# A change to a kernel

A Trainium2 kernel in raw Bass. Each change is traced through the code before it is run; then its result is given, and at the end why.

## The inputs

From the reference program:

~~~python
kernel_name = 'mk_audio_tower_d1_tok_audfeat1024_r4_fa134e'
~~~

The reference program's inputs, by name, type and shape:

~~~text
x: float32 [4, 512, 256]
L0_tok_general_token: float32 [1, 1, 256]
L0_tok_W_qkv: float32 [256, 768]
L0_tok_b_qkv: float32 [768]
L0_tok_W_proj: float32 [256, 256]
L0_tok_b_proj: float32 [256]
L0_tok_ln_g: float32 [256]
L0_tok_ln_b: float32 [256]
L0_attn_pos: float32 [511, 1, 256]
L0_attn_in_proj_weight: float32 [768, 256]
L0_attn_in_proj_bias: float32 [768]
L0_attn_pos_proj_weight: float32 [256, 256]
L0_attn_pos_proj_bias: float32 [256]
L0_attn_out_proj_weight: float32 [256, 256]
L0_attn_out_proj_bias: float32 [256]
L0_attn_r_w_bias: float32 [16, 16]
L0_attn_r_r_bias: float32 [16, 16]
L0_ffn_gate_w: float32 [32, 256]
L0_ffn_gate_bias: float32 [32]
L0_ffn_expert_gate: float32 [32, 128, 256]
L0_ffn_expert_up: float32 [32, 128, 256]
L0_ffn_expert_down: float32 [32, 256, 128]
L0_ffn_shared_gate: float32 [256, 256]
L0_ffn_shared_up: float32 [256, 256]
L0_ffn_shared_down: float32 [256, 256]
~~~

## The kernel

This version passes the check below. Parts that the changes do not touch are left out, as marked.

~~~python
from contextlib import ExitStack
import numpy as np
import concourse.bass as bass
from concourse import mybir
F32 = mybir.dt.float32
F32R = mybir.dt.float32r
ALU = mybir.AluOpType
ACT = mybir.ActivationFunctionType
AX_X = mybir.AxisListType.X
B, N, C, H = 4, 512, 256, 16
HD = C // H
L = N + 1
LP = 516
HALF = LP // 2
KC = C // 128
# ... lines 16 to 18 left out
CH = 103
QSIZE = [CH] * 4 + [LP - 4 * CH]
KSIZE = [CH] * 4 + [L - 4 * CH]
PAIRS = H // 2
# ... lines 23 to 29 left out
INNER = 128
UNITS = 4
# ... lines 32 to 36 left out
WU = 3 * KC * INNER
RING = 6
def f32(ap):
    return ap.bitcast(F32)
# ... lines 41 to 49 left out
def token_attention(nc, d, h0, early, early_loaded):
    with ExitStack() as ctx:
        def sb(name, shape, dt=F32):
            return ctx.enter_context(nc.sbuf_tensor("a_" + name, shape, dt))
        def sem(name):
            return ctx.enter_context(nc.semaphore("a_" + name))
        x = sb("x", [128, KC, B, LP])
        w_qk = early[:, 0:KC * 2 * PAIRS * 128].rearrange("p (k i n) -> p k i n", k=KC, i=2)
        w_v = sb("w_v", [128, KC, C])
        w_proj = sb("w_proj", [128, KC, C])
        cols = sb("cols", [128, 64])
        rows = sb("rows", [128, 2, C])
        ident = sb("ident", [128, 128])
        mean_all = sb("mean_all", [128, 128])
        B_QK, CB_QK, MASK, B_P, LN_G, LN_B, GT = 0, 16, 32, 34, 36, 38, 40
        whi = sb("whi", [128, KC, 2, PAIRS * 128], F32R)
        wlo = sb("wlo", [128, KC, 2, PAIRS * 128], F32R)
        vhi = sb("vhi", [128, KC, C], F32R)
# ... lines 68 to 81 left out
        ctok = sb("ctok", [CH, NCH, C])
        ctxt = sb("ctxt", [128, NCH, KC, CH])
        g = sb("g", [128, 32])
# ... lines 85 to 90 stand in the diff
        w_high = sem("w_high")
        w_low = sem("w_low")
        x_high = sem("x_high")
# ... lines 94 to 111 left out
        PRO = halves("P", 0, range(4)) + halves("M", 0, range(20)) + halves("N", 0, range(2))
# ... lines 113 to 143 left out
                pe.wait_ge(freed[u.slot], u.n)
        def span(half):
            return slice(half * HALF, half * HALF + HALF)
# ... lines 147 to 160 stand in the diff
                pool.wait_ge(k_zeroed, 1)
                nc.gpsimd.memset(f32(k_op[0:64, 1]), 0.0).then_inc(k_zeroed, 1)
                pool.wait_ge(k_zeroed, 2)
# ... lines 164 to 166 left out
            def _(pe):
                gp = ps_o[:, 0, :]
                pe.wait_ge(loaded, LOADED)
                for j in range(KC):
                    for k in range(KC):
                        m = nc.tensor.matmul(gp[:, j:j + 1], w_proj[:, k, 128 * j:128 * j + 128],
                                             cols[:, GT + k:GT + k + 1], start=k == 0, stop=k == KC - 1)
                m.then_inc(gt_pe, 1)
                pe.wait_ge(gt_dve, 1)
                for k in range(KC):
                    m = nc.tensor.matmul(gp[:, 2:3], mean_all[:], g[:, k:k + 1], start=k == 0, stop=k == KC - 1)
                m.then_inc(gt_pe, 1)
                pe.wait_ge(gt_dve, 3)
                for k in range(KC):
                    m = nc.tensor.matmul(gp[:, 3:4], mean_all[:], g[:, 4 + k:5 + k], start=k == 0, stop=k == KC - 1)
                m.then_inc(gt_pe, 1)
                def project(u, pair, qk, half):
                    fill_wait(pe, u)
                    c0 = pair * 128
                    split_matmul(nc, u.tile[:, 0:HALF],
                                 [(whi[:, k, qk, c0:c0 + 128], wlo[:, k, qk, c0:c0 + 128]) for k in range(KC)],
                                 [(xhi[:, k, span(half)], xlo[:, k, span(half)])
                                  for k in range(KC)]).then_inc(filled[u.slot], 1)
                def values(u, c):
                    fill_wait(pe, u)
                    ks = slice(c * CH, c * CH + KSIZE[c])
                    split_matmul(nc, u.tile[0:KSIZE[c], 0:C],
                                 [(xhi[:, k, ks], xlo[:, k, ks]) for k in range(KC)],
                                 [(vhi[:, k, :], vlo[:, k, :]) for k in range(KC)]).then_inc(filled[u.slot], 1)
# ... lines 196 to 203 left out
                def turn_max(u, pl, half):
                    fill_wait(pe, u)
                    for c in range(NCH):
                        lo, hi = c * CH, c * CH + QSIZE[c]
                        a, z = max(lo, half * HALF), min(hi, half * HALF + HALF)
                        if a < z:
                            m = nc.tensor.matmul(u.tile[:, a - half * HALF:z - half * HALF],
                                                 mcols[0:QSIZE[c], pl, c, :], ident[0:QSIZE[c], a - lo:z - lo],
# ... lines 212 to 219 left out
                def weigh_values(grp, c, piece, b, s, last):
                    half, quarter = piece // 2, piece % 2
                    a, z = quarter * (HALF // 2 + 1), HALF // 2 + 1 if quarter == 0 else HALF
                    for j in range(4):
                        consumed(pe, use("T", s, 4 * c + j, half, b, last))
                        m = nc.tensor.matmul(ps_o[32 * j:32 * j + 32, half, a:z],
                                             vaug[0:KSIZE[c], c, 4 * grp + j, :],
# ... lines 227 to 234 stand in the diff
                    for half in range(2):
                        project(pro("P", i, half), i // 2, i % 2, half)
                for i in range(4):
# ... lines 238 to 243 left out
                for i in range(2):
                    for half in range(2):
                        project(pro("N", i, half), 2, i, half)
                def batch(b, last):
                    for s in range(1, 5):
# ... lines 249 to 291 left out
                        for half, (c0, c1) in enumerate(((0, 4), (4, NCH))):
                            u = use("S", s, 0, half, b, last)
                            fill_wait(pe, u)
                            for c in range(c0, c1):
                                at = (c - c0) * 128
                                m = nc.tensor.transpose(u.tile[0:CH, at:at + 128], osb[:, c * CH:c * CH + CH], ident[:])
                            m.then_inc(filled[u.slot], 1)
                    pe.wait_ge(ctx_ready, b * 4 + 5)
                    for i, (c0, c1) in enumerate(TURNS):
                        u = use("C", 4, i, 0, b, last)
                        fill_wait(pe, u)
                        for c in range(c0, c1):
                            for k in range(KC):
                                at = ((c - c0) * KC + k) * 128
                                m = nc.tensor.transpose(u.tile[:, at:at + CH], ctok[:, c, k * 128:k * 128 + 128],
                                                        ident[0:CH, 0:CH])
                        m.then_inc(filled[u.slot], 1)
                    for i, (c0, c1) in enumerate(TURNS):
                        consumed(pe, use("C", 4, i, 0, b, last))
                        for c in range(c0, c1):
                            u = use("O", 4, c, 0, b, last)
                            fill_wait(pe, u)
                            for k in range(KC):
                                m = nc.tensor.matmul(u.tile[0:CH, 0:C], ctxt[:, c, k, :], w_proj[:, k, :],
                                                     start=k == 0, stop=k == KC - 1)
                            m.then_inc(filled[u.slot], 1)
                with pe.Fori(0, B - 1) as b:
                    batch(b, False)
                batch(B - 1, True)
# ... lines 321 to 331 stand in the diff
                def high_part(u, pair, qk):
                    act.wait_ge(filled[u.slot], u.n + 1)
                    cb = CB_QK + qk * PAIRS + pair
                    nc.scalar.activation(part[:, u.slot, :], u.tile[:, 0:HALF],
                                         ACT.Identity, bias=cols[:, cb:cb + 1],
                                         scale=cols[:, MASK + qk:MASK + qk + 1]).then_inc(part_ready, 1)
                act.wait_ge(gt_dve, 10)
# ... lines 339 to 342 left out
                for i in range(2):
                    for half in range(2):
                        high_part(pro("N", i, half), 2, i)
                def batch(b, last):
                    for s in range(1, 5):
# ... lines 348 to 362 left out
                        nc.scalar.activation(osb[:].rearrange("p (h n) -> p h n", h=2), ps_o[:, :, 0:HALF],
                                             ACT.Copy).then_inc(o_copied, 1)
# ... lines 365 to 368 left out
                    for i, (c0, c1) in enumerate(TURNS):
                        u = use("C", 4, i, 0, b, last)
                        act.wait_ge(filled[u.slot], u.n + 1)
# ... lines 372 to 377 stand in the diff
            @block.vector
            def _(dve):
                gp = ps_o[:, 0, :]
                def c_(i, n=1):
                    return cols[:, i:i + n]
                dve.sem_inc(ctx_ready, 1)
                dve.wait_ge(gt_pe, 1)
                nc.vector.tensor_tensor(g[:, 0:2], gp[:, 0:2], c_(B_P, 2), ALU.add).then_inc(gt_dve, 1)
                dve.wait_ge(gt_pe, 2)
                dve.wait_ge(gt_dve, 1)
                nc.vector.tensor_scalar(g[:, 2:4], g[:, 0:2], gp[:, 2:3], None, ALU.subtract).then_inc(gt_dve, 1)
                dve.wait_ge(gt_dve, 2)
                nc.vector.tensor_tensor(g[:, 4:6], g[:, 2:4], g[:, 2:4], ALU.mult).then_inc(gt_dve, 1)
                dve.wait_ge(gt_pe, 3)
                nc.vector.tensor_scalar(g[:, 7:8], gp[:, 3:4], EPS, None, ALU.add).then_inc(gt_dve, 1)
                dve.wait_ge(gt_act, 1)
                nc.vector.reciprocal(g[:, 9:10], g[:, 8:9]).then_inc(gt_dve, 1)
                dve.wait_ge(gt_dve, 5)
                nc.vector.scalar_tensor_tensor(g[:, 10:11], g[:, 9:10], g[:, 9:10], g[:, 7:8], ALU.mult,
                                               ALU.mult).then_inc(gt_dve, 1)
                dve.wait_ge(gt_dve, 6)
                nc.vector.tensor_scalar(g[:, 11:12], g[:, 10:11], -0.5, 1.5, ALU.mult, ALU.add).then_inc(gt_dve, 1)
                dve.wait_ge(gt_dve, 7)
                nc.vector.tensor_scalar(g[:, 12:14], g[:, 2:4], g[:, 9:10], g[:, 11:12], ALU.mult,
                                        ALU.mult).then_inc(gt_dve, 1)
                dve.wait_ge(gt_dve, 8)
                nc.vector.tensor_tensor(g[:, 14:16], g[:, 12:14], c_(LN_G, 2), ALU.mult).then_inc(gt_dve, 1)
# ... lines 405 to 417 stand in the diff
                                            f32(xhi[:]), ALU.subtract).then_inc(x_low, 1)
                def operand(u, pair, qk, half, n):
                    dve.wait_ge(part_ready, n + 1)
# ... lines 421 to 423 left out
                    for dst, lo, hi in parts:
                        m = nc.vector.scalar_tensor_tensor(dst, u.tile[lo:hi, 0:HALF], cols[lo:hi, cb:cb + 1],
                                                           f32(part[lo:hi, u.slot, :]), ALU.add, ALU.subtract)
# ... lines 427 to 434 left out
                def negate(n):
                    nc.vector.tensor_tensor(mx1[:], mx[:, :, :, 0], mx[:, :, :, 1], ALU.max).then_inc(max_done, 1)
                    dve.wait_ge(max_done, n + 1)
                    nc.vector.tensor_scalar(negm[:], mx1[:], -1.0, None, ALU.mult).then_inc(neg_done, 1)
# ... lines 439 to 443 left out
                    nc.vector.tensor_tensor(cols_of[:, :, :, :, 49], neg4, cols_of[:, :, :, :, 48],
                                            ALU.subtract).then_inc(mcols_ready, 1)
# ... lines 446 to 450 left out
                dve.wait_ge(zero_mx, 1)
                for i in range(20):
                    for half in range(2):
# ... lines 454 to 459 stand in the diff
                def batch(b, last):
                    for s in range(1, 5):
                        ahead = not (last and s == 4)
                        if s == 1:
                            for c in range(NCH):
                                u = use("V", s, c, 0, b, last)
                                dve.wait_ge(filled[u.slot], u.n + 1)
                                nc.vector.tensor_tensor(
                                    vaug[0:KSIZE[c], c, :, 0:HD],
                                    u.tile[0:KSIZE[c], 0:C].rearrange("p (h d) -> p h d", h=H),
                                    rows[0:KSIZE[c], 0, :].rearrange("p (h d) -> p h d", h=H),
                                    ALU.add).then_inc(freed[u.slot], 1)
                        for i in range(2):
                            for half in range(2):
# ... lines 474 to 476 left out
                                nc.vector.tensor_tensor(q, f32(q), u.tile[:, 0:HALF], ALU.add).then_inc(freed[u.slot], 1)
# ... lines 478 to 494 left out
                        for half, (c0, c1) in enumerate(((0, 4), (4, NCH))):
# ... lines 496 to 500 left out
                            nc.vector.tensor_tensor(
                                ctok[:, c0:c1, 64 * (s - 1):64 * s].rearrange("p c (j x) -> p c j x", j=4),
                                heads[:, :, :, 0:HD], rsum[:, c0:c1].unsqueeze(3).to_broadcast([CH, c1 - c0, 4, HD]),
                                ALU.mult).then_inc(freed[u.slot], 1)
                            consumed(dve, u)
                        dve.sem_inc(ctx_ready, 1)
                    for c in range(NCH):
                        u = use("O", 4, c, 0, b, last)
                        dve.wait_ge(filled[u.slot], u.n + 1)
                        nc.vector.tensor_tensor(h0[:, bass.ds(b * NCH + c, 1), :].rearrange("p t f -> p (t f)"),
                                                u.tile[0:CH, 0:C], rows[0:CH, 1, :],
                                                ALU.add).then_inc(freed[u.slot], 1)
# ... lines 513 to 515 left out
EARLY_PARTS = [("w_in", KC * QKVB), ("w_q", KC * C), ("w_pos", KC * C), ("w_out", KC * C), ("w_gate", KC * E),
               ("own", KC * REL * H), ("pos", KC * REL), ("small", 16), ("ident", 128)]
EARLY = sum(n for _, n in EARLY_PARTS)
def early_views(early):
    views, a = [], 0
    for name, n in EARLY_PARTS:
        v = early[:, a:a + n]
# ... lines 523 to 529 stand in the diff
        def sem(name):
            return ctx.enter_context(nc.semaphore("b_" + name))
        W2 = REL * H
        w_in, w_q, w_pos, w_out, w_gate, own, pos, small, ident = early_views(early)
# ... lines 534 to 571 left out
        rows_loaded = sem("rows_loaded")
# ... lines 573 to 577 left out
        bias_ready = sem("bias_ready")
# ... lines 579 to 626 left out
        def weighted_values(engine, p, t):
            return engine.tensor_tensor(
                prod[:, t, :, :].rearrange("p s (h e) -> p s h e", e=HD),
                sc[:, t, :].rearrange("p (s h) -> p s h", h=H).unsqueeze(3).to_broadcast([CH, B, H, HD]),
                tiles_of(p)[:, :, 2 * C:3 * C].rearrange("p s (h e) -> p s h e", e=HD), ALU.mult)
        def tiles_of(p):
            return buffer(p)[:, 0:B * QKVB].rearrange("p (t f) -> p t f", t=B)
        with nc.Block() as block:
            @block.sync
# ... lines 636 to 641 stand in the diff
                    for b in range(B):
                        m = nc.tensor.transpose(tb[:, k, b * CH:(b + 1) * CH], xn[:, b, 128 * k:128 * k + 128],
                                                ident[0:CH, 0:CH])
# ... lines 645 to 660 left out
                pe.wait_ge(early_loaded, 16)
# ... lines 662 to 671 left out
                for k in range(KC):
                    m = nc.tensor.matmul(xb[:, 1, W2 * 2:W2 * 3], qrr_all[:, k, :], pblk[:, k, :],
                                         start=k == 0, stop=k == KC - 1)
# ... lines 675 to 684 stand in the diff
                    def turn_output(b):
                        n = c * B + b
                        pe.wait_ge(ctx_ready, n + 1 + 1)
                        pe.wait_ge(c_copied, n - 1 + 2)
                        pe.wait_ge(lg_read, c + 1)
                        for k in range(KC):
                            m = nc.tensor.transpose(xb[:, b % 2, k * 128:k * 128 + CH],
                                                    ctx_t[:, b, 128 * k:128 * k + 128], ident[0:CH, 0:CH])
# ... lines 693 to 743 left out
            def _(pool):
                P = nc.gpsimd
                pool.wait_ge(rows_loaded, ROWS)
                pool.wait_ge(early_loaded, 16)
                P.tensor_scalar(ones2[:], ident[0:2, :], 0.0, 1.0, ALU.mult, ALU.add)
                P.tensor_tensor(in_rows[:, 0, 0:C], in_rows[:, 0, 0:C], in_rows[:, 1, 0:C], ALU.add).then_inc(bias_ready, 1)
                for i, (a, z) in enumerate(((0, 3 * C), (3 * C, QKVB))):
# ... lines 751 to 753 left out
                    else:
                        pool.wait_ge(bias_ready, 1)
                    P.tensor_copy(parts, row).then_inc(bias_ready, 1)
                    pool.wait_ge(bias_ready, 4 * i + 2)
                    P.tensor_tensor(row, row, f32(parts), ALU.subtract).then_inc(bias_ready, 1)
                    pool.wait_ge(bias_ready, 4 * i + 3)
                    P.tensor_scalar(row, row, pick[:, 1:2], None, ALU.mult)
                    P.tensor_scalar(parts, f32(parts), pick[:, 0:1], None, ALU.mult).then_inc(bias_ready, 1)
                    pool.wait_ge(bias_ready, 4 * i + 4)
                    P.tensor_tensor(parts, f32(parts), row, ALU.add).then_inc(bias_ready, 1)
                def chunk(c, p, ahead):
# ... lines 765 to 767 left out
                    for t in (1, 2, 3):
                        nc.gpsimd.tensor_tensor(prod[:, t, :, :], qk[:, t, 0:C].unsqueeze(1).to_broadcast([CH, B, C]),
                                                qk[:, :, C:2 * C], ALU.mult).then_inc(qk_done, 1)
                    hb = of_chunk(h0[:], c)
                    nc.gpsimd.tensor_tensor(hb, hb, out_row[0:CH, :].unsqueeze(1).to_broadcast([CH, B, C]),
                                            ALU.add).then_inc(h_bias, 1)
# ... lines 774 to 778 left out
            def _(act):
                act.wait_ge(early_loaded, 16)
# ... lines 781 to 785 left out
                nc.scalar.activation(ghi[:], w_gate, ACT.Copy).then_inc(setup_act, 1)
                def high(c):
                    for k in range(KC):
                        act.wait_ge(turned, c * KC + k + 1)
                        nc.scalar.activation(hT[:, k, :], tb[:, k, 0:BLKP], ACT.Copy).then_inc(hi_ready, 1)
# ... lines 791 to 798 left out
                def store_projection(k, p, b):
                    act.wait_ge(qkv_full, k * B + b + 1)
                    nc.scalar.activation(tiles_of(p)[:, b, :], pq[b % 2][0:CH].rearrange("p i n -> p (i n)")[:, 0:QKVB],
                                         ACT.Copy).then_inc(qkv_read, 1)
# ... lines 803 to 817 left out
                def chunk(c, p, ahead):
                    for b in range(B):
# ... lines 820 to 822 left out
                        nc.scalar.activation(cT[:, b % 2, :, :],
                                             xb[:, b % 2, 0:256].rearrange("p (k n) -> p k n", k=KC)[:, :, 0:CH],
                                             ACT.Copy).then_inc(c_copied, 1)
# ... lines 826 to 839 left out
                    for k in range(KC):
                        act.wait_ge(x2_turned, c * KC + k + 1)
                        nc.scalar.activation(xT[:, k, :], xb[:, k, 0:BLKP], ACT.Copy).then_inc(x2hi, 1)
# ... lines 843 to 864 left out
                    nc.scalar.activation(lgT[0:E, :], xb[0:E, 0, 0:BLKP], ACT.Copy).then_inc(lgT_read, 1)
# ... lines 866 to 868 left out
                    nc.scalar.activation(of_chunk(lg[:], c), xb[0:CH, 1, :].rearrange("p (b e) -> p b e", b=B)[:, :, 0:E],
                                         ACT.Copy).then_inc(lg_read, 1)
# ... lines 871 to 873 left out
            def _(dve):
# ... lines 875 to 902 left out
                dve.wait_ge(early_loaded, 16)
# ... lines 904 to 920 left out
                dve.wait_ge(rows_loaded, ROWS)
# ... lines 922 to 927 left out
                def low(c):
                    for k in range(KC):
                        dve.wait_ge(hi_ready, c * KC + k + 1)
                        V.tensor_tensor(hTl[:, k, :], tb[:, k, 0:BLKP], f32(hT[:, k, :]),
                                        ALU.subtract).then_inc(lo_ready, 1)
# ... lines 933 to 939 left out
                V.tensor_tensor(glo[:], w_gate, f32(ghi[:]), ALU.subtract).then_inc(rel_ready, 1)
# ... lines 941 to 946 left out
                def scores(c, p, do):
# ... lines 948 to 957 left out
                    V.tensor_tensor(by_head, by_head, over_s, ALU.subtract).then_inc(shifted, 1)
# ... lines 959 to 962 left out
                def chunk(c, p, ahead):
# ... lines 964 to 970 left out
                    step(V.tensor_tensor(m2[:], sc[:, :, 0:2 * H], sc[:, :, 2 * H:4 * H], ALU.add))
                    step(V.tensor_tensor(m1[:], m2[:, :, 0:H], m2[:, :, H:2 * H], ALU.add))
                    step(V.reciprocal(m1[:], m1[:]))
                    V.tensor_tensor(by_head, by_head, over_s, ALU.mult).then_inc(p_ready, 1)
                    dve.wait_ge(p_ready, c + 1)
                    for t in range(B):
# ... lines 977 to 980 left out
                        step(V.tensor_tensor(prod[:, t, 0:2, :], prod[:, t, 0:2, :], prod[:, t, 2:4, :], ALU.add))
                        V.tensor_tensor(ctx_t[:, t, :], prod[:, t, 0, :], prod[:, t, 1, :], ALU.add).then_inc(ctx_ready, 1)
# ... lines 983 to 985 left out
                    for b in range(B):
                        t = b * NCH + c
                        dve.wait_ge(out_full, c * B + b + 1 + 2)
                        V.tensor_tensor(hs[:, b, :], pq[b // 2][0:CH, b % 2, 0:C],
                                        h0[:, bass.ds(t, 1), :].rearrange("p t f -> p (t f)"), ALU.add).then_inc(h_done, 1)
# ... lines 991 to 1002 left out
                    for k in range(KC):
                        dve.wait_ge(x2hi, c * KC + k + 1)
                        V.tensor_tensor(xTl[:, k, :], xb[:, k, 0:BLKP], f32(xT[:, k, :]),
# ... lines 1006 to 1012 stand in the diff
        def sem(name):
            return ctx.enter_context(nc.semaphore("e_" + name))
        stage = sb("stage", [128, 2, UNITS * WU])
        wh = sb("wh", [128, 2, UNITS * WU], F32R)
        wl = sb("wl", [128, 2, UNITS * WU], F32R)
        sel_in = early[0:2 * E, :].rearrange("p (e n) -> p e n", e=E)
# ... lines 1019 to 1025 stand in the diff
            a = h0[:].rearrange("p t n -> p (t n)")[:, used[0]:used[0] + n]
            used[0] += n
            if len(shape) == 3:
                return a.rearrange("p (t g e) -> p t g e", t=shape[0], g=shape[1])
            return a.rearrange("p (t e) -> p t e", t=shape[0])
        choice, masked, left = (area(TILES, E) for _ in range(3))
        top = area(TILES, TOPK)
        big, small = (area(TILES * EGROUPS, GE // 2) for _ in range(2))
# ... lines 1034 to 1039 stand in the diff
        hv = sb("hv", [128, 2, BLKP])
        hh = sb("hh", [128, 2, BLKP], F32R)
        hl = sb("hl", [128, 2, BLKP], F32R)
        ps = [[ctx.enter_context(nc.psum_tensor(f"e_{n}{i}", [128, 512], F32)) for n in ("g", "u", "w")]
              for i in range(2)]
        ps_y = [ctx.enter_context(nc.psum_tensor(f"e_y{i}", [128, 512], F32)) for i in range(KC)]
        sel_loaded = sem("sel_loaded")
        sel_ready = sem("sel_ready")
        rows_loaded = sem("rows_loaded")
        scored = sem("scored")
# ... lines 1050 to 1053 left out
        w_loaded = [sem("w_loaded0"), sem("w_loaded1")]
        w_high = sem("w_high")
        w_low = sem("w_low")
# ... lines 1057 to 1068 left out
        with nc.Block() as block:
            def yv(nb):
                return y[:].rearrange("p k t n -> p k (t n)")[:, :, bass.ds(nb * BLKP, BLKP)]
# ... lines 1072 to 1082 stand in the diff
                with sp.Fori(0, NB) as nb:
                    sp.wait_ge(y_added, (G - 1) * NB + nb + 2)
                    sp.dma_start(out.rearrange("(k p) n -> p k n", k=KC)[:, :, bass.ds(nb * BLKP, BLKP)],
                                 yv(nb)).then_inc(stored, 16)
                sp.wait_ge(stored, NB * 16)
            def xv(x, k, nb):
                return x[:, k].rearrange("p t n -> p (t n)")[:, bass.ds(nb * BLKP, BLKP)]
            def weights(slot, u, kind, k):
                a = u * WU + kind * KC * INNER + k * INNER
                return wh[:, slot, a:a + INNER], wl[:, slot, a:a + INNER]
            @block.gpsimd
            def _(pool):
                def split_weights(i, a, z):
                    pool.wait_ge(w_high, i + 1)
                    s = i % 2
                    return nc.gpsimd.tensor_tensor(wl[:, s, a:z], stage[:, s, a:z], f32(wh[:, s, a:z]), ALU.subtract)
                PART = UNITS * WU // 8
                for n in range(NB * groups[0][0]):
                    if 1 <= n <= 8:
                        m = split_weights(1, (n - 1) * PART, n * PART)
                        if n == 8:
                            m.then_inc(w_low, 1)
                    pool.wait_ge(high_done, n + 1)
                    nc.gpsimd.tensor_tensor(hl[:, n % 2, :], hv[:, n % 2, :], f32(hh[:, n % 2, :]),
                                            ALU.subtract).then_inc(low_done, 1)
                for i in range(2, G):
                    split_weights(i, 0, UNITS * WU).then_inc(w_low, 1)
            @block.tensor
            def _(pe):
                def up(i, u, nb, n):
# ... lines 1113 to 1115 left out
                    xs = [(xv(xh, k, nb), xv(xl, k, nb)) for k in range(KC)]
# ... lines 1117 to 1133 left out
                def turn_route():
                    pe.wait_ge(sel_ready, 1)
                    pe.wait_ge(rows_loaded, 32)
                    pe.wait_ge(routed, 1)
                    for t in range(TILES):
# ... lines 1139 to 1145 stand in the diff
                pe.sem_inc(down_done, 2)
                pe.wait_ge(w_low, 1)
                for u in range(2):
                    up(0, u, 0, u)
                for i, (U, _) in enumerate(groups):
                    def block_of(nb, nxt):
                        for u in range(U):
# ... lines 1153 to 1157 left out
                            elif nxt < G:
                                if u == U - 2:
                                    pe.wait_ge(w_low, nxt + 1)
# ... lines 1161 to 1168 left out
            def _(act):
                def store_route():
                    for k in range(TILES // 4):
# ... lines 1172 to 1181 stand in the diff
                def silu(slot, n):
# ... lines 1183 to 1188 stand in the diff
                        for u in range(U):
                            n = nb * U + base[i] + u
                            if before_last and u == U - 1:
# ... lines 1192 to 1196 left out
                            nc.scalar.activation(hh[:, u % 2, :], hv[:, u % 2, :], ACT.Copy).then_inc(high_done, 1)
                    block_of(0, False)
                    if i == 0:
# ... lines 1200 to 1202 left out
                        nc.scalar.activation(sel[:], sel_in, ACT.Copy).then_inc(sel_ready, 1)
# ... lines 1204 to 1206 left out
                        continue
# ... lines 1208 to 1213 left out
            def _(dve):
# ... lines 1215 to 1218 left out
                def multiply(shared, slot, n, first=False):
# ... lines 1220 to 1222 left out
                    if shared:
                        V.tensor_tensor(hv[:, slot, :], sg[:, slot, :], ps[slot][1][:, 0:BLKP],
                                        ALU.mult).then_inc(h_ready, 1)
                        return
                    V.tensor_tensor(su[:, slot, :], sg[:, slot, :], ps[slot][1][:, 0:BLKP],
                                    ALU.mult).then_inc(mul_done, 1)
                    dve.wait_ge(mul_done, n + 1 - base[1])
                    V.tensor_tensor(hv[:, slot, :], su[:, slot, :], ps[slot][2][:, 0:BLKP],
                                    ALU.mult).then_inc(h_ready, 1)
# ... lines 1232 to 1242 left out
                def group_sums():
                    dve.wait_ge(scored, 1)
                    dve.wait_ge(rows_loaded, 32)
# ... lines 1246 to 1250 left out
                    for half in (2, 1):
                        b0, b1 = big[:, :, 0:half], big[:, :, half:2 * half]
# ... lines 1253 to 1259 left out
                def group_ranks():
                    link(V.memset(rank, 0.0))
                    for i in range(1, EGROUPS):
                        link(V.tensor_tensor(beat[:, :, 0:EGROUPS - i], gs[:, :, 0:EGROUPS - i], gs[:, :, i:EGROUPS],
                                             ALU.is_ge))
                        link(V.tensor_tensor(rank[:, :, i:EGROUPS], rank[:, :, i:EGROUPS], beat[:, :, 0:EGROUPS - i],
                                             ALU.add))
                        link(V.tensor_scalar(beat[:, :, 0:EGROUPS - i], beat[:, :, 0:EGROUPS - i], -1.0, 1.0,
                                             ALU.mult, ALU.add))
                        link(V.tensor_tensor(rank[:, :, 0:EGROUPS - i], rank[:, :, 0:EGROUPS - i],
                                             beat[:, :, 0:EGROUPS - i], ALU.add))
                def mask_groups():
                    link(V.tensor_scalar(beat, rank, KGROUPS - 0.5, None, ALU.is_lt))
                    link(V.tensor_tensor(masked.rearrange("p t (g e) -> p (t g) e", e=GE),
                                         choice.rearrange("p t (g e) -> p (t g) e", e=GE),
                                         beat.rearrange("p t g -> p (t g)").unsqueeze(2).to_broadcast(
                                             [CH, TILES * EGROUPS, GE]), ALU.mult))
# ... lines 1277 to 1284 left out
                def chosen_sums():
                    link(V.tensor_tensor(left, left, masked, ALU.not_equal))
                    link(V.tensor_tensor(left, left, lg[:], ALU.mult))
                    link(V.tensor_reduce(gsum[:, :, 0:1], left, AX_X, ALU.add))
                def weigh():
                    link(V.tensor_scalar(gsum[:, :, 0:1], gsum[:, :, 0:1], 1e-20, None, ALU.add))
                    link(V.reciprocal(gsum[:, :, 1:2], gsum[:, :, 0:1]))
                    link(V.tensor_tensor(left, left, gsum[:, :, 1:2].to_broadcast([CH, TILES, E]), ALU.mult))
                    link(V.tensor_scalar(left, left, ROUTED_SCALING, None, ALU.mult))
                def split_route():
                    link(V.tensor_copy(whi_r[:], left))
                    V.tensor_copy(w64[:, :, 0:E], f32(whi_r[:]))
                    V.tensor_tensor(w64[:, :, E:2 * E], left, f32(whi_r[:]), ALU.subtract).then_inc(routed, 1)
# ... lines 1298 to 1304 stand in the diff
                    def block_of(nb, end):
                        for u in range(U):
                            n = nb * U + base[i] + u
# ... lines 1308 to 1311 left out
                            if i == 0:
                                if n in router:
                                    router[n]()
                                continue
                            dve.wait_ge(high_done, n + 1)
                            V.tensor_tensor(hl[:, u % 2, :], hv[:, u % 2, :], f32(hh[:, u % 2, :]),
                                            ALU.subtract).then_inc(low_done, 1)
# ... lines 1319 to 1326 left out
def build(nc, d, out):
    with ExitStack() as ctx:
        def sb(name, shape, dt=F32):
            return ctx.enter_context(nc.sbuf_tensor(name, shape, dt))
# ... lines 1331 to 1343 stand in the diff
    from concourse import mybir as _mybir
    from concourse.bass_utils import run_bass_kernel_spmd as _run
    v = {k: _np.asarray(a) for k, a in inputs.items()}
# ... lines 1347 to 1355 left out
    xt = v["x"].transpose(2, 0, 1)
    xt = _np.concatenate([xt, xt[:, :, 0:LP - N]], axis=2)
    a["xt"] = xt.reshape(KC, 128, B, LP).transpose(1, 0, 2, 3)
# ... lines 1359 to 1371 left out
    a["w_qk"] = fold(wqk.reshape(C, -1)).reshape(128, KC, 2, PAIRS * 128)
    a["w_v"] = fold(wqkv[:, 2 * C:])
    a["w_proj"] = fold(v["L0_tok_W_proj"])
    cols = _np.zeros((128, 64), dt)
    cols[:, 0:16] = bqk.reshape(16, 128).T
    cols[:, 16:32] = mbqk.reshape(16, 128).T
    cols[:, 32:34] = mask.reshape(128, 2)
# ... lines 1379 to 1432 left out
~~~

## The check

Each version is built for the chip and then run in the instruction-level simulator with its race detector on. The run must end, and the outputs must be finite and agree with the reference within bounds. A version can fail by a data race, a semaphore race, a deadlock, NaN or inf, wrong values, a read of memory that it has not written, or a refusal by the build. The simulator fills memory that was never written with NaN and refuses most reads of bytes that still belong to an earlier tile.

## Change 1, to the kernel above

~~~diff
--- before.py
+++ after.py
@@ -85,6 +85,10 @@
         ring = [ctx.enter_context(nc.psum_tensor(f"a_ring{i}", [128, 512], F32)) for i in range(RING)]
         ps_o = ctx.enter_context(nc.psum_tensor("a_ps_o", [128, 2, 512], F32))
         loaded = sem("loaded")
+        w_loaded = sem("w_loaded")
+        v_loaded = sem("v_loaded")
+        x_loaded = sem("x_loaded")
+        others_loaded = sem("others_loaded")
         gt_pe = sem("gt_pe")
         gt_dve = sem("gt_dve")
         gt_act = sem("gt_act")
@@ -147,14 +151,18 @@
         with nc.Block() as block:
             @block.sync
             def _(sp):
-                for dst, src in ((x, d["xt"]), (w_proj, d["w_proj"]), (cols, d["cols"]), (rows, d["rows"]),
-                                 (ident, d["ident"]), (mean_all, d["mean_all"]),
-                                 (w_qk, d["w_qk"]), (w_v, d["w_v"])):
+                for dst, src in ((w_proj, d["w_proj"]), (cols, d["cols"]), (ident, d["ident"]),
+                                 (mean_all, d["mean_all"]), (rows, d["rows"])):
                     sp.dma_start(dst[:], src).then_inc(loaded, 16)
-                sp.wait_ge(w_high, 1)
-                sp.wait_ge(w_low, 1)
+                for i in range(2):
+                    sp.dma_start(w_qk[:, :, i], d["w_qk"][:, :, i]).then_inc(w_loaded, 16)
+                sp.dma_start(w_v[:], d["w_v"]).then_inc(v_loaded, 16)
+                sp.dma_start(x[:, :, 0], d["xt"][:, :, 0]).then_inc(x_loaded, 16)
+                sp.dma_start(x[:, :, 1:B], d["xt"][:, :, 1:B]).then_inc(others_loaded, 16)
+                sp.wait_ge(w_high, 2)
+                sp.wait_ge(w_low, 2)
                 sp.dma_start(early[:, 0:EARLY], d["early"]).then_inc(early_loaded, 16)
-            LOADED = 128
+            LOADED = 5 * 16
             @block.gpsimd
             def _(pool):
                 nc.gpsimd.memset(f32(k_op[64:128, 0]), 0.0).then_inc(k_zeroed, 1)
@@ -227,8 +235,8 @@
                                              probs[0:KSIZE[c], (4 * c + j) % 8, half * HALF + a:half * HALF + z],
                                              start=c == 0 and quarter == 0, stop=c == NCH - 1 and quarter == 1)
                     return m
-                pe.wait_ge(w_high, 2)
-                pe.wait_ge(w_low, 2)
+                pe.wait_ge(w_high, 3)
+                pe.wait_ge(w_low, 3)
                 pe.wait_ge(x_high, 1)
                 pe.wait_ge(x_low, 1)
                 for i in range(4):
@@ -321,11 +329,13 @@
             @block.scalar
             def _(act):
                 act.sem_inc(o_copied, 1)
-                act.wait_ge(loaded, LOADED)
-                nc.scalar.activation(whi[:], w_qk[:], ACT.Copy).then_inc(w_high, 1)
-                nc.scalar.activation(vhi[:], w_v[:], ACT.Copy).then_inc(w_high, 1)
                 act.wait_ge(gt_dve, 4)
                 nc.scalar.activation(g[:, 8:9], g[:, 7:8], ACT.Sqrt).then_inc(gt_act, 1)
+                for i in range(2):
+                    act.wait_ge(w_loaded, 16 * (i + 1))
+                    nc.scalar.activation(whi[:, :, i], w_qk[:, :, i], ACT.Copy).then_inc(w_high, 1)
+                act.wait_ge(v_loaded, 16)
+                nc.scalar.activation(vhi[:], w_v[:], ACT.Copy).then_inc(w_high, 1)
                 def split_x(b):
                     nc.scalar.activation(xhi[:], x[:, :, bass.ds(b, 1), :].rearrange("p k b n -> p k (b n)"),
                                          ACT.Copy).then_inc(x_high, 1)
@@ -372,6 +382,7 @@
                         nc.scalar.activation(ctxt[:, c0:c1].rearrange("p c k n -> p (c k) n"),
                                              u.tile[:].rearrange("p (c n) -> p c n", n=128)[:, 0:(c1 - c0) * KC, 0:CH],
                                              ACT.Copy).then_inc(freed[u.slot], 1)
+                act.wait_ge(gt_dve, 11)
                 with act.Fori(0, B - 1) as b:
                     batch(b, False)
                 batch(B - 1, True)
@@ -405,13 +416,18 @@
                 dve.wait_ge(gt_dve, 9)
                 nc.vector.tensor_tensor(g[:, 16:18], g[:, 14:16], c_(LN_B, 2), ALU.add).then_inc(gt_x, 1)
                 dve.wait_ge(gt_x, 1)
-                for k in range(KC):
-                    m = nc.vector.tensor_scalar(x[:, k, :, N], ident[:, 0:B], 0.0, g[:, 16 + k:17 + k],
-                                                ALU.mult, ALU.add)
-                m.then_inc(gt_dve, 1)
-                dve.wait_ge(w_high, 2)
-                nc.vector.tensor_tensor(wlo[:], w_qk[:], f32(whi[:]), ALU.subtract).then_inc(w_low, 1)
+                for i in range(2):
+                    dve.wait_ge(w_high, i + 1)
+                    nc.vector.tensor_tensor(wlo[:, :, i], w_qk[:, :, i], f32(whi[:, :, i]), ALU.subtract).then_inc(w_low, 1)
+                dve.wait_ge(w_high, 3)
                 nc.vector.tensor_tensor(vlo[:], w_v[:], f32(vhi[:]), ALU.subtract).then_inc(w_low, 1)
+                def general_column(b0, b1):
+                    for k in range(KC):
+                        m = nc.vector.tensor_scalar(x[:, k, b0:b1, N], ident[:, b0:b1], 0.0, g[:, 16 + k:17 + k],
+                                                    ALU.mult, ALU.add)
+                    m.then_inc(gt_dve, 1)
+                dve.wait_ge(x_loaded, 16)
+                general_column(0, 1)
                 def split_x(b):
                     dve.wait_ge(x_high, b + 1)
                     nc.vector.tensor_tensor(xlo[:], x[:, :, bass.ds(b, 1), :].rearrange("p k b n -> p k (b n)"),
@@ -454,6 +470,8 @@
                         maxima(pro("M", i, half), i, half)
                 dve.wait_ge(zeroed, 2)
                 negate(0)
+                dve.wait_ge(others_loaded, 16)
+                general_column(1, B)
                 for i in range(2):
                     for half in range(2):
                         operand(pro("N", i, half), 2, i, half, 8 + 2 * i + half)
@@ -523,7 +541,7 @@
         a += n
         views.append(v if name in ("small", "ident") else v.rearrange("p (k n) -> p k n", k=KC))
     return views
-def relative_attention(nc, d, h0, early, early_loaded, y, xh, xl, lg):
+def relative_attention(nc, d, h0, early, early_loaded, y, xh, xl, lg, shared_w, shared_loaded):
     with ExitStack() as ctx:
         def sb(name, shape, dt=F32):
             return ctx.enter_context(nc.sbuf_tensor("b_" + name, shape, dt))
@@ -636,6 +654,7 @@
             def _(sp):
                 for dst, name in ((in_rows, "in_rows"), (out_row, "out_row"), (pick, "pick")):
                     sp.dma_start(dst[:], d[name]).then_inc(rows_loaded, 16)
+                sp.dma_start(shared_w[:], d["w_exp"][0, :, 0:2 * WU]).then_inc(shared_loaded, 16)
             @block.tensor
             def _(pe):
                 def turn(k, c):
@@ -675,10 +694,11 @@
                 m.then_inc(setup_pe, 1)
                 pe.wait_ge(setup_act, 1)
                 pe.wait_ge(rel_ready, 3)
-                pe.wait_ge(bias_ready, 9)
                 for k in range(2):
                     turn_chunk(k)
                     pe.wait_ge(lo_ready, k * KC + KC + 1)
+                    if k == 0:
+                        pe.wait_ge(bias_ready, 9)
                     for b in range(B):
                         project(k, b)
                 def chunk(c, p, ahead):
@@ -1006,7 +1026,7 @@
                                         ALU.subtract).then_inc(x2lo, 1)
                     assert steps[0] == STEPS or not more
                 chunks(dve, chunk)
-def experts(nc, d, h0, early, lg, y, xh, xl, out):
+def experts(nc, d, h0, early, lg, shared_w, shared_loaded, y, xh, xl, out):
     with ExitStack() as ctx:
         def sb(name, shape, dt=F32):
             return ctx.enter_context(nc.sbuf_tensor("e_" + name, shape, dt))
@@ -1019,7 +1039,6 @@
         sel = sb("sel", [2 * E, E, 128], F32R)
         route = sb("route", [2 * E, TP], F32R)
         gate_row = sb("gate_row", [128, E])
-        ident = sb("ident", [128, 128])
         used = [0]
         def area(*shape):
             n = int(np.prod(shape))
@@ -1034,6 +1053,7 @@
         gs, beat, rank = (area(TILES, EGROUPS) for _ in range(3))
         gsum = area(TILES, 2)
         w64 = area(TILES, 2 * E)
+        ident = area(1, CH).rearrange("p t e -> p (t e)")
         whi_r = sb("whi_r", [CH, TILES, E], F32R)
         sg = sb("sg", [128, 2, BLKP])
         su = sb("su", [128, 2, BLKP])
@@ -1072,11 +1092,13 @@
             @block.sync
             def _(sp):
                 for i, (n, _) in enumerate(groups):
+                    if i == 0:
+                        continue
                     if i == 1:
                         sp.dma_start(gate_row[:], d["gate_row"]).then_inc(rows_loaded, 16)
-                        sp.dma_start(ident[:], d["ident"]).then_inc(rows_loaded, 16)
+                        sp.dma_start(ident, d["ident"][0:CH, 0:CH]).then_inc(rows_loaded, 16)
                         sp.dma_start(sel_in, d["sel"]).then_inc(sel_loaded, 16)
-                    if i >= 2:
+                    if i >= 3:
                         sp.wait_ge(w_high, i - 1)
                         sp.wait_ge(w_low, i - 1)
                     sp.dma_start(stage[:, i % 2, 0:n * WU], d["w_exp"][i, :, 0:n * WU]).then_inc(w_loaded[i % 2], 16)
@@ -1139,7 +1161,7 @@
                         if t % 4 == 0 and t >= 8:
                             pe.wait_ge(w_stored, t // 4 - 1)
                         m = nc.tensor.transpose(ps[t // 4 % 2][2][0:2 * E, t % 4 * CH:t % 4 * CH + CH], w64[:, t, :],
-                                                ident[0:CH, 0:CH])
+                                                ident)
                         if t % 4 == 3:
                             m.then_inc(w_turned, 1)
                     pe.wait_ge(w_stored, TILES // 4)
@@ -1172,10 +1194,13 @@
                         act.wait_ge(w_turned, k + 1)
                         nc.scalar.activation(route[:, k * BLKP:(k + 1) * BLKP], ps[k % 2][2][0:2 * E, 0:BLKP],
                                              ACT.Copy).then_inc(w_stored, 1)
-                nc.scalar.activation(lg[:], lg[:], ACT.Sigmoid).then_inc(scored, 1)
                 def split_weights(i):
                     n = groups[i][0]
-                    act.wait_ge(w_loaded[i % 2], 16 * (i // 2 + 1))
+                    if i == 0:
+                        act.wait_ge(shared_loaded, 16)
+                        nc.scalar.activation(wh[:, 0, 0:n * WU], shared_w[:], ACT.Copy).then_inc(w_high, 1)
+                        return
+                    act.wait_ge(w_loaded[i % 2], 16 * ((i + 1) // 2))
                     if i >= 2:
                         act.wait_ge(down_done, base[i - 1] + 2)
                     nc.scalar.activation(wh[:, i % 2, 0:n * WU], stage[:, i % 2, 0:n * WU], ACT.Copy).then_inc(w_high, 1)
@@ -1183,6 +1208,7 @@
                     act.wait_ge(up_full, n + 1)
                     nc.scalar.activation(sg[:, slot, :], ps[slot][0][:, 0:BLKP], ACT.Silu).then_inc(silu_done, 1)
                 split_weights(0)
+                nc.scalar.activation(lg[:], lg[:], ACT.Sigmoid).then_inc(scored, 1)
                 silu(0, 0)
                 for i, (U, _) in enumerate(groups):
                     def block_of(nb, final, before_last=None):
@@ -1298,7 +1324,7 @@
                 router = {1: group_ranks, 2: mask_groups, 3: largest, 4: replace, 5: chosen_sums, 6: weigh, 7: split_route}
                 dve.wait_ge(w_high, 1)
                 n0 = groups[0][0] * WU
-                V.tensor_tensor(wl[:, 0, 0:n0], stage[:, 0, 0:n0], f32(wh[:, 0, 0:n0]), ALU.subtract).then_inc(w_low, 1)
+                V.tensor_tensor(wl[:, 0, 0:n0], shared_w[:], f32(wh[:, 0, 0:n0]), ALU.subtract).then_inc(w_low, 1)
                 group_sums()
                 multiply(True, 0, 0, first=True)
                 for i, (U, e0) in enumerate(groups):
@@ -1331,13 +1357,15 @@
         h0 = sb("h0", [CH, TILES, C])
         early = sb("early", [128, 4096])
         early_loaded = ctx.enter_context(nc.semaphore("early_loaded"))
+        shared_loaded = ctx.enter_context(nc.semaphore("shared_loaded"))
         token_attention(nc, d, h0, early, early_loaded)
         lg = sb("lg", [CH, TILES, E])
+        shared_w = sb("shared_w", [128, 2 * WU])
         y = sb("y", [128, KC, TILES, CH])
         xh = sb("xh", [128, KC, TILES, CH], F32R)
         xl = sb("xl", [128, KC, TILES, CH], F32R)
-        relative_attention(nc, d, h0, early, early_loaded, y, xh, xl, lg)
-        experts(nc, d, h0, early, lg, y, xh, xl, out)
+        relative_attention(nc, d, h0, early, early_loaded, y, xh, xl, lg, shared_w, shared_loaded)
+        experts(nc, d, h0, early, lg, shared_w, shared_loaded, y, xh, xl, out)
 def kernel(**inputs):
     import numpy as _np
     import concourse.bacc as _bacc
~~~

### Trace

1. Hunks in order.
 - New semaphores `w_loaded`, `v_loaded`, `x_loaded`, `others_loaded`.
 - SP loads are reordered: five on `loaded` (LOADED 80), two `w_qk` halves on `w_loaded`, `w_v`, `x` batch 0, and `x` batches 1 to 3. The `early` load now waits for 2 and 2.
 - PE waits `w_high`/`w_low` 3.
 - ACT does Sqrt first, then the splits per half; it waits `gt_dve` 11 before its loop.
 - DVE splits per half; `general_column` runs twice.
 - `shared_w` is loaded in the second phase on `shared_loaded`; the `bias_ready` wait moves.
 - In experts, `ident` moves into `h0`, group 0 uses `shared_w`, the load loop and its counts shift, and Sigmoid moves.
 - `build` allocates `shared_w` and `shared_loaded`.

2. `loaded`: five loads of 16 give 80, and PE waits `LOADED` before its first matmul. DVE reads `cols` after `gt_pe` 1, which follows that wait. ACT's `high_part` reads `cols` after `gt_dve` 10, which is later still. `rows` and `ident` arrive under the same total. A full total admits no partial arrival, so this closes.

3. `w_loaded`: SP runs `for i in range(2): sp.dma_start(w_qk[:, :, i], ...).then_inc(w_loaded, 16)` with nothing between the trips, so both loads are in flight together. ACT runs `act.wait_ge(w_loaded, 16 * (i + 1))`, that is 16 then 32. Could 16 be reached without load 0 being complete? The Trainium skill's DMA page says a load's 16 is made of increments from engines that finish independently, and that two loads in flight on one semaphore can fill the count before the first has landed. It also says that one issuing queue gives no completion order. For example, 15 increments of half 0 plus 1 of half 1 make 16.

4. Does another line order the two? Before that wait ACT has `act.wait_ge(gt_dve, 4)`, which leads back to `loaded` 80, a different semaphore. SP places no wait between trips 0 and 1. The later wait for 32 comes after `whi[:, :, 0]` has already been computed from `w_qk[:, :, 0]`. Nothing closes the first wait: either load's increments can meet it. The consequence is a read of a half that may still be landing, with the semaphore as the root.

5. `v_loaded`, `x_loaded` and `others_loaded` each carry one load and one full wait of 16. `shared_loaded` likewise carries one. These close.

6. Reuse of `early`: `w_high` goes 1, 2 for the halves and 3 for v; `w_low` likewise on DVE. The `early` load waits 2 and 2, so both readers of both `w_qk` halves have finished. PE's 3 and 3 cover `vhi`/`vlo`. No mismatch here.

7. `gt_dve` count: add 1, subtract 2, square 3, EPS 4, reciprocal 5, product 6, 1.5 term 7, scale 8, LN_G 9, `general_column(0, 1)` 10, `general_column(1, B)` 11. ACT waits 10 before its first `x` work, which also orders `x_loaded`. Before the Fori it waits 11, which covers columns and loads of batches 1 to 3. Widths agree: `x[:, k, 1:4, N]` is three wide and so is `ident[:, 1:4]`.

8. Could the wait for 11 hang? DVE reaches the second `general_column` after `negate(0)`, before its N operands. ACT's N `high_part` calls come before its wait and need only PE fills. DVE's early waits need `gt_act` 1 (Sqrt now runs first on ACT) and `w_high` 1 to 3, which ACT issues from loads alone. No cycle appears.

9. `bias_ready` 9 now comes after `turn_chunk(0)` but before `project(0, 0)`. The printed Pool chain waits on loads and its own counts only. The printed transposes in `turn` read `xn` and `ident`, not the bias rows.

10. `shared_w` is 2·768 floats, 6 KiB per partition, alive in phases two and three. The total cannot be formed because many allocations are left out. The copy to `wh[:, 0, 0:n * WU]` needs a first group of two units; `for u in range(2): up(0, u, 0, u)` agrees.

11. Expert loads: group 1 fills slot 1 and waits 16·(2//2)=16; group 2 fills slot 0, 16·(3//2)=16; group 3 slot 1, 32; group 4 slot 0, 32. Group 2 is issued without a wait, but group 0 no longer touches `stage`. Group 3 waits `w_high` 2 and `w_low` 2, so group 1 has been read from slot 1. Unlike step 3, successive loads on one semaphore are separated by that consumption.

12. `ident` in `h0`: the name w64 suggests E = 32. With four groups and top 8 assumed, the area is 1920+160+640+240+40+1280+103=4383 of 5120 columns. `[CH, CH]` suits the transpose of `w64[:, t, :]`. PE waits `rows_loaded` 32, the total of both loads. DVE waits `w_high` 1 and then `scored`; ACT issues them in that order, so Sigmoid's move does not block.

13. Weighing: the only place left open is the partial wait of step 3, present on every run as two unordered increments to one semaphore. Deadlock and wrong indexing closed; space is unproven. Half 0 may be read before it lands, but the earlier fault is the ambiguous wait, so a semaphore race is forecast. The residual doubt is whether the simulator treats loads of one queue as ordered.

Verdict before the run: it fails with a semaphore race (chance of passing: 27 in 100).

### Result

The version failed with a semaphore race.

~~~text
SemaphoreRace: Activation (I-3680) waits for semaphore $103 a_w_loaded >= 16, which can be met by SP (I-57) (incremented it to 16) and also by SP (I-58) (incremented it to 32): on hardware the wait may pass after either.
~~~

## Trying a fix

Steps 3 and 4 found it: I-57 and I-58 are the two `w_qk` half loads by SP, and I-3680 is the wait for 16 by Activation on `a_w_loaded`. A repair can give each half its own count; separate semaphores do so and keep both loads in flight.

~~~diff
--- before.py
+++ after.py
@@ -86,5 +86,5 @@
         ps_o = ctx.enter_context(nc.psum_tensor("a_ps_o", [128, 2, 512], F32))
         loaded = sem("loaded")
-        w_loaded = sem("w_loaded")
+        w_loaded = [sem("w_loaded0"), sem("w_loaded1")]
         v_loaded = sem("v_loaded")
         x_loaded = sem("x_loaded")
@@ -156,5 +156,5 @@
                     sp.dma_start(dst[:], src).then_inc(loaded, 16)
                 for i in range(2):
-                    sp.dma_start(w_qk[:, :, i], d["w_qk"][:, :, i]).then_inc(w_loaded, 16)
+                    sp.dma_start(w_qk[:, :, i], d["w_qk"][:, :, i]).then_inc(w_loaded[i], 16)
                 sp.dma_start(w_v[:], d["w_v"]).then_inc(v_loaded, 16)
                 sp.dma_start(x[:, :, 0], d["xt"][:, :, 0]).then_inc(x_loaded, 16)
@@ -333,5 +333,5 @@
                 nc.scalar.activation(g[:, 8:9], g[:, 7:8], ACT.Sqrt).then_inc(gt_act, 1)
                 for i in range(2):
-                    act.wait_ge(w_loaded, 16 * (i + 1))
+                    act.wait_ge(w_loaded[i], 16)
                     nc.scalar.activation(whi[:, :, i], w_qk[:, :, i], ACT.Copy).then_inc(w_high, 1)
                 act.wait_ge(v_loaded, 16)
~~~

Each half load now has a semaphore to itself, and its only wait asks for the full 16, so no other increment can meet it. The cost is one more semaphore. The other loads close by full totals or by the waits on `w_high` and `w_low` between reuses of a slot. What remains is a fault in the later phases that the early stop hid, chiefly the `ident` area in `h0` or the moved `bias_ready` wait, which left-out lines could upset; a pass is likelier. Chance of passing: 82 in 100.

The patched version passed the check.

The run confirms that the message is gone and that the whole patched version passes in the simulator; it was not run on a chip. The patch cures the fault and adds no order between the two loads: both halves stay in flight, and nothing of the change is given up. The `bias_ready` move and the `ident` area passed with the rest, but no run tested them alone. No other printed wait needs mending. A count for each half was not the only possible repair: a wait for the total of 32 before the first copy would also close the race, but the first copy would then wait for both halves.

## Why change 1 failed

The Trainium skill's DMA page gives the deciding rule: a DMA's 16 is made up by engines that finish independently, and issue order on a queue is not completion order. The first `whi[:, :, i]` copy could therefore read bytes of `w_qk` that have not landed. Before the change all eight loads stood on `loaded`, and the wait was for their total of 128.

The trace in hindsight. The forecast of a semaphore race was right, and steps 3 and 4 decided it. One reason in step 8 is false: ACT does not issue `gt_act` 1 and `w_high` 1 to 3 from loads alone, since `act.wait_ge(gt_dve, 4)` stands before them, as step 4 itself notes. Its conclusion holds, because DVE raises `gt_dve` to 4 before it waits for `gt_act` 1. Recounted, `loaded` reaches 5·16 = 80, `gt_dve` reaches 11, the stage waits of groups 1 to 4 are 16, 16, 32, 32, and the `h0` area is 4383 of 5120 columns under the assumed sizes. Step 12 rested on assumed constants, and step 9 on a Pool chain that is partly left out and on a `turn_chunk` whose body is not printed. The result settles step 13's doubt for this wait: the checker does not take the increments of these two loads of one queue as ordered. The patched version leaves the `bias_ready` move, `shared_w` and the `ident` area unchanged, so they and the space total pass the check.

To carry over. When several DMAs share a semaphore, as when one load is split so that compute can start on the first part, check that no wait asks for less than the total of those that may be in flight together. Wait for that full total, give each load its own semaphore, or issue the later load only after a wait for the earlier count.
